# A change to a kernel

A Trainium2 kernel in raw Bass. Each change is traced through the code before it is run; then its result is given, and at the end why.

## The inputs

The reference program's inputs, by name, type and shape:

~~~text
x: float32 [8, 64, 256, 256]
L0_conv_gn_w: float32 [64]
L0_conv_gn_b: float32 [64]
L0_conv_gate_w: float32 [64, 64]
L0_conv_gate_b: float32 [64]
L0_conv_upd_w: float32 [64, 64]
L0_conv_upd_b: float32 [64]
L1_conv_norm1_w: float32 [64]
L1_conv_norm1_b: float32 [64]
L1_conv_fgn1_w: float32 [64, 2, 3, 3]
L1_conv_fgn1_b: float32 [64]
L1_conv_fgn2_w: float32 [1152, 64, 1, 1]
L1_conv_fgn2_b: float32 [1152]
L1_conv_norm2_w: float32 [64]
L1_conv_norm2_b: float32 [64]
L1_conv_ffn1_w: float32 [128, 64, 1, 1]
L1_conv_ffn1_b: float32 [128]
L1_conv_ffn2_w: float32 [64, 128, 1, 1]
L1_conv_ffn2_b: float32 [64]
~~~

## The kernel

This version passes the check below. Parts that the changes do not touch are left out, as marked.

~~~python
import numpy as np
import concourse.bass as bass
from concourse import mybir
from contextlib import ExitStack
FP32 = mybir.dt.float32
BF16 = mybir.dt.bfloat16
I32 = mybir.dt.int32
ALU = mybir.AluOpType
ACT = mybir.ActivationFunctionType
AX = mybir.AxisListType
C = 64
S = 256
HW = S * S
P = 128
KW = S // 2 + 1
GROUPS = 8
TAPS = 9
PW = KW + 2
TILE = 170
TILES = 20
CHUNK = TILE * TILES
CHUNKS = -(-S * PW // CHUNK)
FLAT_OUT = CHUNK * CHUNKS
HALO = 2 * PW + 2
# ... lines 25 to 27 left out
BLK = 512
BLKS = SPAN // BLK
NCH = S // ROWS
LNJ = SPAN // P
PI = float(np.pi)
PI_BELOW = 3.1415925
class Memory:
    def __init__(self, nc, stack):
        self.nc, self.stack = nc, stack
    def sb(self, name, shape, dt=FP32):
        return self.stack.enter_context(self.nc.sbuf_tensor(name, shape, dt))
    def ps(self, name, shape):
        return self.stack.enter_context(self.nc.psum_tensor(name, shape, FP32))
# ... lines 41 to 44 left out
def group_norm_statistics(nc, x_pairs, n_pairs, cst, d_scale, d_shift):
    span = 4096
    chunks = n_pairs * HW // span
    per = span // BLK
    with ExitStack() as stack:
# ... lines 50 to 60 left out
        shift = m.sb("st_shift", [P, n_pairs])
        eps = m.sb("st_eps", [P, 1])
        ps_mean = m.ps("st_ps_mean", [P, n_pairs])
        ps_var = m.ps("st_ps_var", [P, n_pairs])
        loaded = m.sems("st_loaded")
        counted = m.sems("st_counted")
        consts = m.sem("st_consts")
# ... lines 68 to 72 left out
        with nc.Block() as block:
            @block.sync
            def _(sp):
                sp.dma_start(group_avg[:, :], cst["group_avg"]).then_inc(consts, 16)
                for half in range(2):
                    rows = slice(half * C, half * C + C)
                    sp.dma_start(wb[rows, 0:1], cst["gn_w"]).then_inc(consts, 16)
                    sp.dma_start(wb[rows, 1:2], cst["gn_b"]).then_inc(consts, 16)
                with sp.Fori(0, n_pairs) as a:
                    with sp.Fori(0, HW // span // 2) as i:
                        for s in range(2):
                            sp.wait_ge(counted[s], a * (HW // span // 2) + (i + 1))
                            sp.dma_start(x_in[s][:, :], view[a, i * 2 + s, :, :]).then_inc(loaded[s], 16)
                sp.wait_ge(result_ready, 2)
                sp.dma_start(d_scale, scale[:, :]).then_inc(stored, 16)
                sp.dma_start(d_shift, shift[:, :]).then_inc(stored, 16)
                sp.wait_ge(stored, 32)
            @block.vector
            def _(dve):
                n = [0]
                def link(ins):
                    n[0] += 1
                    ins.then_inc(step, 1)
# ... lines 96 to 99 left out
                with dve.Fori(0, chunks // 2) as i:
                    for s in range(2):
                        dve.wait_ge(loaded[s], i * 16 + 16)
                        for k in range(per):
                            ins = dve.bn_stats(stats[:, bass.ds(i * (2 * per) + (s * per + k), 1), :],
                                               x_in[s][:, k * BLK:(k + 1) * BLK])
                        ins.then_inc(counted[s], 1)
# ... lines 107 to 109 left out
                for a in range(n_pairs):
                    ins = dve.bn_aggr(mv[:, a, :], stats[:, a * each:(a + 1) * each, :])
                link(ins)
# ... lines 113 to 117 left out
                link(dve.tensor_tensor(std[:, :], std[:, :], std[:, :], ALU.mult))
# ... lines 119 to 121 left out
                link(dve.tensor_scalar(scale[:, :], scale[:, :], wb[:, 0:1], None, ALU.mult))
                link(dve.tensor_tensor(shift[:, :], mean_g[:, :], scale[:, :], ALU.mult))
                dve.tensor_scalar(shift[:, :], shift[:, :], -1.0, wb[:, 1:2], ALU.mult, ALU.add).then_inc(result_ready, 2)
# ... lines 125 to 132 left out
            def _(act):
                act.wait_ge(std_ready, 1)
                act.wait_ge(var_ready, 1)
                act.activation(std[:, :], ps_var[:, :], ACT.Sqrt, bias=eps[:, 0:1]).then_inc(std_ready, 1)
def load_layer_norm_constants(eng, cst, center, var_pack, spread, sem):
    eng.dma_start(center[:, :], cst["center"]).then_inc(sem, 16)
    eng.dma_start(var_pack[:, :, :], cst["var_pack"]).then_inc(sem, 16)
    eng.dma_start(spread[:, :, :], cst["spread"]).then_inc(sem, 16)
def gated_scan_layer(nc, x_pairs, n_pairs, cst, d_scale, d_shift, d_y, d_xn):
    with ExitStack() as stack:
# ... lines 143 to 163 left out
        bias = m.sb("sc_bias", [P, 2])
        neg_bias = m.sb("sc_neg_bias", [P, 1])
        scale, shift = m.sb("sc_scale", [P, n_pairs]), m.sb("sc_shift", [P, n_pairs])
# ... lines 167 to 169 left out
        ps_gate = [m.ps(f"sc_ps_gate{i}", [P, BLK]) for i in range(2)]
        ps_upd = [m.ps(f"sc_ps_upd{i}", [P, BLK]) for i in range(2)]
        ps_center = [m.ps(f"sc_ps_center{i}", [P, BLK]) for i in range(2)]
        ps_var = m.ps("sc_ps_var", [P, BLK])
        ps_spread = m.ps("sc_ps_spread", [P, BLK])
        consts, zeroed, made = m.sem("sc_consts"), m.sem("sc_zeroed"), m.sem("sc_made")
# ... lines 176 to 185 left out
        def schedule(eng, start_pair, front, middle, back):
            with eng.Fori(0, n_pairs) as a:
                k0 = a * NCH
                start_pair(a)
                front(a, 0, 0, k0, a * half)
                front(a, 1, 1, k0 + 1, a * half)
                middle(a, 0, 0, k0, a * half)
                with eng.Fori(1, half) as i:
                    for s in range(2):
                        front(a, i * 2 + s, s, k0 + i * 2 + s, a * half + i)
                        back(a, i * 2 + (s - 2), s, k0 + i * 2 + (s - 2), a * half + i - 1)
                        middle(a, i * 2 + (s - 1), 1 - s, k0 + i * 2 + (s - 1),
                               a * half + i - (1 - s))
                back(a, NCH - 2, 0, k0 + NCH - 2, a * half + half - 1)
                middle(a, NCH - 1, 1, k0 + NCH - 1, a * half + half - 1)
                back(a, NCH - 1, 1, k0 + NCH - 1, a * half + half - 1)
        def nothing(*_):
            pass
        cols = lambda t, b: t[:, b * BLK:(b + 1) * BLK]
        row = lambda t, r: t[:, r * S:(r + 1) * S]
# ... lines 206 to 209 left out
        with nc.Block() as block:
            @block.sync
            def _(sp):
                load_layer_norm_constants(sp, cst, center, var_pack, spread, consts)
                sp.dma_start(scale[:, :], d_scale).then_inc(consts, 16)
                sp.dma_start(shift[:, :], d_shift).then_inc(consts, 16)
                sp.wait_ge(zeroed, 1)
                for h in range(2):
                    r = slice(h * C, h * C + C)
                    sp.dma_start(w_raw[r, 0, r], cst["gate_wT"]).then_inc(consts, 16)
                    sp.dma_start(w_raw[r, 1, r], cst["upd_wT"]).then_inc(consts, 16)
                    sp.dma_start(b_raw[r, :], cst["gate_upd_b"]).then_inc(consts, 16)
                    sp.dma_start(ln_wb[r, 0:1], cst["norm1_w"]).then_inc(consts, 16)
                    sp.dma_start(ln_wb[r, 1:2], cst["norm1_b"]).then_inc(consts, 16)
# ... lines 224 to 226 left out
                schedule(sp, nothing, front, nothing, nothing)
# ... lines 228 to 231 left out
            def _(pe):
# ... lines 233 to 236 left out
                def start_pair(a):
                    pe.wait_ge(folded, a + 1)
                    pe.wait_ge(gates_done, a * (NCH * BLKS) + 2)
                    for j in range(2):
                        ins = pe.matmul(ps_gate[0][:, j:j + 1], w_raw[:, j, :], shift_a[:, :], start=True, stop=True)
                    ins.then_inc(bias_mm, 1)
# ... lines 243 to 252 left out
                def middle(a, n, s, k, ks):
# ... lines 254 to 260 left out
                    for j in range(LNJ):
                        ins = pe.matmul(ps_var[0:2 * LNJ, 0:P], var_pack[:, j, :], square[:, j * P:(j + 1) * P],
                                        start=(j == 0), stop=(j == LNJ - 1))
                    ins.then_inc(var_mm, 1)
                def back(a, n, s, k, ks):
                    pe.wait_ge(rstd_done, k + 2)
                    per = BLK // P
                    for b in range(BLKS):
                        pe.wait_ge(normed, k * BLKS + (b + 1))
                        for j in range(per):
                            ins = pe.matmul(ps_spread[:, j * P:(j + 1) * P], spread[:, b * per + j, :], rstd[:, :],
                                            start=True, stop=True)
                        ins.then_inc(spread_mm, 1)
                schedule(pe, start_pair, front, middle, back)
            @block.scalar
            def _(act):
# ... lines 277 to 283 left out
                def front(a, n, s, k, ks):
                    act.wait_ge(row_done, k * ROWS + ROWS)
                    act.wait_ge(fed, k + 1)
                    for b in range(BLKS):
                        act.wait_ge(gate_mm, k * BLKS + (b + 2))
                        act.activation(cols(gate[s], b), ps_gate[b % 2][:, :], ACT.Sigmoid, bias=bias[:, 0:1])
                        act.activation(cols(keep[s], b), ps_gate[b % 2][:, :], ACT.Sigmoid, bias=neg_bias[:, 0:1],
                                       scale=-1.0).then_inc(gates_done, 1)
                def middle(a, n, s, k, ks):
                    for b in range(BLKS):
# ... lines 294 to 297 left out
                        act.activation(cols(centered[s], b), ps_center[b % 2][:, :], ACT.Identity,
# ... lines 299 to 301 left out
                    act.activation(std[:, :], ps_var[0:2 * LNJ, 0:P], ACT.Sqrt,
                                   bias=eps[0:2 * LNJ, 0:1]).then_inc(std_done, 1)
                    act.wait_ge(y_done, k + 3)
                    act.dma_start(y_v[a, n, :, :], y[s][:, :]).then_inc(y_stored[s], 16)
                def back(a, n, s, k, ks):
                    act.wait_ge(normed, k * BLKS + (BLKS + 1))
                    act.activation(xn[s][:, :], xn[s][:, :], ACT.Identity, bias=ln_wb[:, 1:2]).then_inc(xn_done, 1)
                    act.wait_ge(xn_done, k + 1)
                    act.dma_start(xn_v[a, n, :, :], xn[s][:, :]).then_inc(xn_stored[s], 16)
                schedule(act, start_pair, front, middle, back)
            @block.gpsimd
            def _(pool):
# ... lines 314 to 317 left out
                def front(a, n, s, k, ks):
                    pool.wait_ge(scanned, k + 2)
                    pool.wait_ge(row_done, k * ROWS + 2 * ROWS)
                    pool.tensor_tensor(feed[:, :], keep[s][:, :], across[:, :], ALU.mult).then_inc(fed, 1)
# ... lines 322 to 325 left out
                schedule(pool, nothing, front, nothing, nothing)
            @block.vector
            def _(dve):
# ... lines 329 to 337 left out
                def start_pair(a):
# ... lines 339 to 343 left out
                    dve.tensor_copy(scale_a[:, :], scale[:, bass.ds(a, 1)]).then_inc(fold_step, 1)
                    dve.wait_ge(fold_step, a * 3 + 2)
                    dve.tensor_copy(shift_a[:, :], shift[:, bass.ds(a, 1)])
                    dve.tensor_scalar(w_fold[:, :, :], w_raw[:, :, :], scale_a[:, 0:1], None,
                                      ALU.mult).then_inc(folded, 1)
                    dve.wait_ge(row_done, a * (NCH * ROWS) + 2 * ROWS)
                    dve.wait_ge(y_done, a * NCH + 2)
                    dve.memset(row(down[1], ROWS - 1), 0.0).then_inc(fold_step, 1)
                    dve.wait_ge(bias_mm, a + 1)
                    dve.tensor_tensor(bias[:, :], b_raw[:, :], ps_gate[0][:, 0:2], ALU.add).then_inc(fold_step, 1)
                    dve.wait_ge(fold_step, a * 3 + 4)
                    dve.tensor_scalar(neg_bias[:, :], bias[:, 0:1], -1.0, None, ALU.mult).then_inc(bias_ready, 1)
                def front(a, n, s, k, ks):
                    for b in range(BLKS):
# ... lines 358 to 361 left out
                        dve.scalar_tensor_tensor(cols(drive, b), ps_upd[b % 2][:, :], bias[:, 1:2], cols(keep[s], b),
                                                 ALU.add, ALU.mult).then_inc(driven, 1)
                    dve.wait_ge(driven, k * BLKS + (BLKS + 2))
                    dve.wait_ge(fed, k + 2)
                    for r in range(ROWS):
                        ins = dve.tensor_tensor_scan(row(across, r), row(gate[s], r), row(drive, r), 0.0,
                                                     ALU.mult, ALU.add)
                    ins.then_inc(scanned, 1)
                def height_scan(a, n, s, k, ks):
                    dve.wait_ge(fed, k + 3)
                    dve.wait_ge(y_done, k + 1)
                    for r in range(ROWS):
                        above = row(down[1 - s], ROWS - 1) if r == 0 else row(down[s], r - 1)
                        dve.wait_ge(row_done, k * ROWS + (2 * ROWS + r))
                        dve.tensor_tensor(row_part[:, :], row(gate[s], r), above, ALU.mult).then_inc(row_mult, 1)
                        dve.wait_ge(row_mult, k * ROWS + (r + 1))
                        dve.tensor_tensor(row(down[s], r), row_part[:, :], row(feed, r), ALU.add).then_inc(row_done, 1)
# ... lines 379 to 382 left out
                def back(a, n, s, k, ks):
                    dve.wait_ge(xn_stored[s], ks * 16 + 16)
                    for b in range(BLKS):
                        dve.wait_ge(spread_mm, k * BLKS + (b + 2))
                        dve.tensor_tensor(cols(xn[s], b), cols(centered[s], b), ps_spread[:, :],
                                          ALU.mult).then_inc(normed, 1)
                with dve.Fori(0, n_pairs) as a:
# ... lines 390 to 395 left out
                    with dve.Fori(1, half) as i:
# ... lines 397 to 404 left out
def constant_tables():
# ... lines 406 to 415 left out
    part = 2.0 * np.pi * np.outer(kw, n) / S
    twice = np.where(kw == 0, 1.0, 2.0)[:, None]
    from_re = twice * np.cos(part)
    from_im = -twice * np.sin(part)
# ... lines 420 to 429 left out
    tables = {
        "forward": tiles(forward), "inverse_h": tiles(inverse_h), "inverse_w": inverse_w,
        "center": center, "var_pack": var_pack, "spread": spread, "group_avg": group_avg,
        "group_of": (q[:, None] // 2 == q[None, :C]) * 1.0, "neg_identity": -np.eye(P),
# ... lines 434 to 439 left out
def forward_spectrum(nc, d_xn, n_images, cst, d_mp):
    n_batches = n_images * C // BATCH
    with ExitStack() as stack:
# ... lines 443 to 451 left out
        mag = [m.sb(f"fs_mag{s}", [P, BATCH, 2, PW]) for s in range(2)]
        phase = [m.sb(f"fs_phase{s}", [P, BATCH, 2, PW]) for s in range(2)]
        tail = FLAT_IN - (S + 1) * PW
        zeros = m.sb("fs_zeros", [P, tail])
        tiny = m.sb("fs_tiny", [P, 2])
        ps_col = [m.ps(f"fs_ps_col{i}", [P, 2, BLK]) for i in range(2)]
        ps_spec = [m.ps(f"fs_ps_spec{i}", [P, 2, BLK]) for i in range(2)]
        consts, zeroed, border = m.sem("fs_consts"), m.sem("fs_zeroed"), m.sem("fs_border")
# ... lines 460 to 469 left out
        rows_v = d_mp[:, :, PW:PW + S * PW].rearrange("g (n l) (t p w) -> g n t p l w", l=BATCH, p=P, w=PW)
# ... lines 471 to 477 left out
        def schedule(eng, batch):
            batch(0, 0, None)
            with eng.Fori(0, n_batches // 2 - 1) as i:
                batch(i * 2 + 1, 1, (i * 2, 0, i))
                batch(i * 2 + 2, 0, (i * 2 + 1, 1, i))
            i = n_batches // 2 - 1
            batch(i * 2 + 1, 1, (i * 2, 0, i))
        last = (n_batches - 1, 1, n_batches // 2 - 1)
        with nc.Block() as block:
            @block.sync
            def _(sp):
                sp.dma_start(forward[:, :, :, :], cst["forward"]).then_inc(consts, 16)
                sp.wait_ge(zeroed, 1)
                with sp.Fori(0, n_border) as j:
                    sp.dma_start(border_v[j, :, 0:PW], zeros[0:C, 0:PW]).then_inc(border, 16)
                    sp.dma_start(border_v[j, :, (S + 1) * PW:FLAT_IN], zeros[0:C, :]).then_inc(border, 16)
                with sp.Fori(0, n_batches) as b:
# ... lines 495 to 500 left out
            def _(pe):
# ... lines 502 to 504 left out
                def along_height(b, c):
# ... lines 506 to 510 left out
                    for wt in range(2):
                        for t in range(2):
                            ins = pe.matmul(ps_col[c % 2][:, wt, 0:2 * KW],
                                            x_in[c // LOAD][:, t, c % LOAD, wt * P:wt * P + P],
                                            forward[:, t, 0, :], start=(t == 0), stop=(t == 1))
                    ins.then_inc(col_mm, 1)
                def along_width(k, c):
# ... lines 518 to 521 left out
                    for kt in range(2):
                        for wt in range(2):
                            for ri in range(2):
                                left = z[:, wt, ri * KW:ri * KW + P] if kt == 0 else mirrored[c % 2][:, wt, ri, :]
                                ins = pe.matmul(ps_spec[c % 2][:, kt, 0:2 * KW], left,
                                                forward[:, wt, 0 if ri == 0 else 1 + kt, :],
                                                start=(wt == 0 and ri == 0), stop=(wt == 1 and ri == 1))
                    ins.then_inc(spec_mm, 1)
# ... lines 530 to 534 left out
                schedule(pe, batch)
                along_width(n_batches * BATCH - 1, BATCH - 1)
            @block.scalar
            def _(act):
# ... lines 539 to 547 left out
                def copy_spectrum(k, c, s, n):
# ... lines 549 to 551 left out
                    act.activation(spec[s][:, c, :, :], ps_spec[c % 2][:, :, 0:2 * KW], ACT.Identity,
                                   bias=tiny[:, 1:2]).then_inc(spec_copied, 1)
                def polar(step, n, s, ns):
# ... lines 555 to 560 left out
                    elif step == 1:
                        act.wait_ge(summed, n + 1)
                        act.activation(work_b[:, :, :], work_a[:, :, :], ACT.Sqrt).then_inc(rooted, 1)
                    elif step == 3:
# ... lines 565 to 570 left out
                        act.activation(inner(mag[s]), work_b[:, :, :], ACT.Identity, bias=tiny[:, 0:1]).then_inc(mag_done, 1)
                    elif step == 5:
# ... lines 573 to 575 left out
                    elif step == 7:
                        act.wait_ge(mag_done, n + 1)
                        act.wait_ge(phase_done, n + 2)
                        for g, plane in enumerate((mag[s], phase[s])):
                            for t in range(2):
                                act.dma_start(rows_v[g, n, t, :, :, :], plane[:, :, t, :]).then_inc(stored[s], 16)
# ... lines 582 to 588 left out
                schedule(act, batch)
                copy_spectrum(n_batches * BATCH - 1, BATCH - 1, 1, n_batches - 1)
                for c in range(BATCH):
                    polar(c, *last)
# ... lines 593 to 595 left out
            def _(pool):
# ... lines 597 to 602 left out
                def polar(n, s):
# ... lines 604 to 606 left out
                    pool.tensor_tensor(work_a[:, :, :], work_a[:, :, :], re_im(s)[1], ALU.mult).then_inc(ratio, 1)
                with pool.Fori(0, n_batches // 2) as i:
# ... lines 609 to 611 left out
            def _(dve):
# ... lines 613 to 615 left out
                def mirror(k, c):
                    dve.wait_ge(col_copied, k + 3)
                    dve.wait_ge(spec_mm, k + 1)
                    for ri in range(2):
                        first = ri * KW
                        ins = dve.tensor_copy(mirrored[c % 2][:, :, ri, :],
                                              by_col[c % 2][:, :, first + 1:first + KW][:, :, ::-1])
                    ins.then_inc(col_mirrored, 1)
                def polar(step, n, s, ns):
# ... lines 625 to 632 left out
                        dve.scalar_tensor_tensor(work_a[:, :, :], work_c[:, :, :], 1e-18, work_b[:, :, :],
                                                 ALU.max, ALU.add).then_inc(divisor, 1)
                    elif step == 3:
                        dve.wait_ge(divisor, n + 1)
                        dve.tensor_scalar(work_c[:, :, :], re, 0.0, PI, ALU.is_lt, ALU.mult).then_inc(half_turn, 1)
                        dve.wait_ge(half_turn, n * 2 + 1)
                        c_int = work_c[:, :, :].bitcast(I32)
                        dve.scalar_tensor_tensor(c_int, im.bitcast(I32), SIGN, c_int,
                                                 ALU.bitwise_and, ALU.bitwise_or).then_inc(half_turn, 1)
                    elif step == 6:
                        dve.wait_ge(angle, n + 1)
                        b_int = work_b[:, :, :].bitcast(I32)
                        dve.scalar_tensor_tensor(b_int, re.bitcast(I32), SIGN, b_int,
                                                 ALU.bitwise_and, ALU.bitwise_xor).then_inc(signed, 1)
                        dve.wait_ge(signed, n + 1)
                        dve.wait_ge(half_turn, n * 2 + 2)
                        dve.wait_ge(stored[s], ns * 64 + 16)
                        dve.scalar_tensor_tensor(inner(phase[s]), work_b[:, :, :], 2.0, work_c[:, :, :],
                                                 ALU.mult, ALU.add).then_inc(phase_done, 1)
                def batch(n, s, former):
                    for c in range(BATCH):
                        mirror(n * BATCH + c, c)
                        if former:
                            polar(c, *former)
                schedule(dve, batch)
                for c in range(BATCH):
                    polar(c, *last)
def dynamic_filter(nc, d_mp, n_images, cst, d_f):
# ... lines 661 to 667 stand in the diff
        hidden = m.sb("df_hidden", [C + 1, 2 * CHUNK])
        sums = m.sb("df_sums", [P, 2, 2 * CHUNK])
        turned = m.sb("df_turned", [P, CHUNK])
        terms = [m.sb(f"df_terms{t}", [P, 2, TAPS, TILE]) for t in range(2)]
        partial = [m.sb(f"df_partial{t}", [P, 2, 4, TILE]) for t in range(2)]
# ... lines 673 to 686 stand in the diff
        logit_mm, max_done, shifted = m.sem("df_logit_mm"), m.sem("df_max_done"), m.sem("df_shifted")
        exped, window_used, halved = m.sem("df_exped"), m.sem("df_window_used"), m.sem("df_halved")
        sum_step, sum_done = m.sem("df_sum_step"), m.sem("df_sum_done")
        log_taken, log_seen, inverted = m.sem("df_log_taken"), m.sem("df_log_seen"), m.sem("df_inverted")
        divided, filtered, quarter_step = m.sem("df_divided"), m.sem("df_filtered"), m.sem("df_quarter_step")
        trig_done, result_done, stored = m.sem("df_trig_done"), m.sem("df_result_done"), m.sem("df_stored")
# ... lines 693 to 711 stand in the diff
            chunk(N - 1, False, True)
            for seg in range(len(segments)):
                between(N - 1, seg)
        def nothing(*_):
            pass
# ... lines 717 to 723 stand in the diff
                sp.dma_start(filter_w[C:C + 1, :, :], cst["fgn2_bT"]).then_inc(consts, 16)
                sp.dma_start(neg_identity32[:, :], cst["neg_identity"]).then_inc(consts, 16)
                sp.sem_inc(stored, 16)
                def load(n):
                    sp.wait_ge(loaded, n * 32)
                    for g in range(2):
                        sp.dma_start(plane[g * C:g * C + C, bass.ds(n % 3 * WIN, WIN)],
                                     d_mp[g, bass.ds(n // CHUNKS * C, C), bass.ds(n % CHUNKS * CHUNK, WIN)]
                                     ).then_inc(loaded, 16)
                def store(n):
                    sp.wait_ge(result_done, n + 2)
                    sp.wait_ge(stored, n * 32 + 16)
                    for g in range(2):
                        sp.dma_start(d_f[g, bass.ds(n // CHUNKS * C, C), bass.ds(n % CHUNKS * CHUNK, CHUNK)],
                                     turned[g * C:g * C + C, :]).then_inc(stored, 16)
                for n in range(3):
                    load(n)
                sp.wait_ge(window_used, TILES + 2)
                load(3)
                with sp.Fori(1, N - 3) as n:
                    sp.wait_ge(window_used, n * TILES + (TILES + 2))
                    load(n + 3)
                    store(n - 1)
                with sp.Fori(N - 3, N + 1) as n:
                    store(n - 1)
# ... lines 749 to 768 stand in the diff
                                        filter_w[:, tap, :], hidden[:, bass.ds(n % 2 * CHUNK + at(it, t), TILE)],
                                        start=(tap % 3 == 0), stop=False, skip_group_check=True)
                    ins.then_inc(logit_mm, 1)
                    if not last:
                        convolve(n + 1, it, t)
                    pe.wait_ge(max_done, T + 1)
                    for b in range(3):
                        ins = pe.matmul(ps_logit[t][:, b, 0:T3], neg_identity[:, :],
# ... lines 777 to 783 stand in the diff
            @block.scalar
# ... lines 785 to 808 stand in the diff
                        w = sums[:, 0, bass.ds(base, CHUNK)]
                        act.wait_ge(sum_done, n * TILES + (TILES + 2))
                        act.activation(w, w, ACT.Ln).then_inc(log_taken, 1)
                        act.wait_ge(log_taken, n + 1)
                        act.sem_inc(log_seen, 1)
                        act.activation(w, w, ACT.Exp, scale=-1.0).then_inc(inverted, 1)
                    elif seg == 2:
                        theta = sums[C:P, 1, bass.ds(base, CHUNK)]
                        act.wait_ge(filtered, n + 1)
                        act.wait_ge(stored, n * 32 + 16)
                        act.activation(turned[0:C, :], theta, ACT.Abs).then_inc(quarter_step, 1)
                        act.activation(turned[C:P, :], theta, ACT.Sin).then_inc(quarter_step, 1)
                        act.wait_ge(quarter_step, n * 3 + 1)
                        act.activation(turned[0:C, :], turned[0:C, :], ACT.Sin, bias=quarter[0:C, 0:1],
# ... lines 823 to 841 stand in the diff
                    pool.wait_ge(sum_done, T + 1)
                    pool.tensor_tensor(acc[:, 0, :, :], w[:, 0, 0:4, :], w[:, 0, 4:8, :], ALU.add).then_inc(sum_step, 1)
                    pool.wait_ge(sum_step, T * 3 + 1)
                    pool.wait_ge(halved, T + 1)
                    pool.tensor_tensor(acc[:, :, 0:2, :], acc[:, :, 0:2, :], acc[:, :, 2:4, :], ALU.add).then_inc(sum_step, 1)
                    pool.wait_ge(sum_step, T * 3 + 2)
                    pool.tensor_tensor(acc[:, :, 0, :], acc[:, :, 0, :], acc[:, :, 1, :], ALU.add).then_inc(sum_step, 1)
                    pool.wait_ge(result_done, n)
                    pool.wait_ge(sum_step, T * 3 + 3)
                    pool.tensor_tensor(sums[:, :, bass.ds(n % 2 * CHUNK + at(it, t), TILE)], acc[:, :, 0, :],
                                       w[:, :, 8, :], ALU.add).then_inc(sum_done, 1)
                schedule(pool, tile_step, nothing, nothing)
            @block.vector
            def _(dve):
                dve.sem_inc(window_used, 2)
# ... lines 857 to 872 stand in the diff
                    first = plane[:, bass.ds(n % 3 * WIN + at(it, t), TILE)]
                    window = bass.AP(tensor=first.tensor, offset=first.offset,
                                     ap=[list(first.ap[0]), [PW, 3], [1, 3], [1, TILE]])
                    w = terms[t]
                    dve.wait_ge(sum_done, T + 1)
                    dve.wait_ge(exped, T + 3)
                    dve.tensor_tensor(w[:, 1, :, :].rearrange("p (a b) q -> p a b q", a=3),
                                      w[:, 0, :, :].rearrange("p (a b) q -> p a b q", a=3), window,
                                      ALU.mult).then_inc(window_used, 1)
                    dve.wait_ge(window_used, T + 3)
                    dve.tensor_tensor(partial[t][:, 1, :, :], w[:, 1, 0:4, :], w[:, 1, 4:8, :], ALU.add).then_inc(halved, 1)
                def between(n, seg):
                    base = n % 2 * CHUNK
                    whole = sums[:, 1, bass.ds(base, CHUNK)]
                    if seg == 1:
                        dve.wait_ge(inverted, n + 1)
                        dve.tensor_tensor(whole, whole, sums[:, 0, bass.ds(base, CHUNK)], ALU.mult).then_inc(divided, 1)
                        theta = sums[C:P, 1, bass.ds(base, CHUNK)]
                        dve.wait_ge(divided, n + 2)
                        dve.tensor_scalar(theta, theta, PI_BELOW, -PI_BELOW, ALU.min, ALU.max).then_inc(filtered, 1)
                    elif seg == 3:
                        dve.wait_ge(trig_done, n + 1)
                        dve.tensor_tensor(turned[:, :], turned[:, :], whole, ALU.mult).then_inc(result_done, 1)
                find_max(0, 0)
                schedule(dve, tile_step, between, nothing)
def inverse_spectrum(nc, d_f, n_images, cst, d_x):
    n_batches = n_images * C // LOAD
    with ExitStack() as stack:
# ... lines 901 to 908 left out
        ps_re = m.ps("is_ps_re", [P, LOAD, S])
        ps_im = m.ps("is_ps_im", [P, LOAD, S])
        ps_x = m.ps("is_ps_x", [P, LOAD, 2, S])
        consts, loaded, stored = m.sem("is_consts"), m.sems("is_loaded"), m.sems("is_stored")
        re_mm, re_copied, fixed_step, fixed = m.sem("is_re_mm"), m.sem("is_re_copied"), m.sem("is_fixed_step"), m.sem("is_fixed")
        im_mm, im_copied, x_mm, x_copied = m.sem("is_im_mm"), m.sem("is_im_copied"), m.sem("is_x_mm"), m.sem("is_x_copied")
        f_v = d_f[:, :, 0:S * PW].rearrange("g (n l) (t p w) -> g n t p l w", l=LOAD, p=P, w=PW)
        x_v = d_x.rearrange("(n l) (t p) w -> n t p l w", l=LOAD, p=P)
        def schedule(eng, real, imaginary, image_of):
            real(0, 0, 0)
            with eng.Fori(0, n_batches // 2 - 1) as i:
                for s in range(2):
                    imaginary(i * 2 + s, s, i)
                    real(i * 2 + (s + 1), 1 - s, i + s)
                    image_of(i * 2 + s, s, i)
            i = n_batches // 2 - 1
            imaginary(i * 2, 0, i)
            real(i * 2 + 1, 1, i)
            image_of(i * 2, 0, i)
            imaginary(i * 2 + 1, 1, i)
            image_of(i * 2 + 1, 1, i)
        def nothing(*_):
            pass
        with nc.Block() as block:
            @block.sync
            def _(sp):
                sp.dma_start(inverse_h[:, :, :, :], cst["inverse_h"]).then_inc(consts, 16)
                sp.dma_start(inverse_w[:, :, :], cst["inverse_w"]).then_inc(consts, 16)
                def load(n, s, ns):
                    sp.wait_ge(im_mm, n * 2)
                    for g, part in enumerate((f_re, f_im)):
                        for t in range(2):
                            sp.dma_start(part[s][:, t, :, :], f_v[g, n, t, :, :, 0:KW]).then_inc(loaded[s], 16)
# ... lines 942 to 945 left out
                schedule(sp, load, nothing, store)
# ... lines 947 to 949 left out
            def _(pe):
                pe.sem_inc(im_mm, 4)
                pe.wait_ge(consts, 32)
                def along_height(n, s, out, tables, copied, signal):
                    for c in range(LOAD):
                        if c % 2 == 0:
                            pe.wait_ge(copied, n * 2 + (c // 2 + 1))
                        for t in range(2):
                            for ri, part in enumerate((f_re, f_im)):
                                ins = pe.matmul(out[:, c, :], part[s][:, t, c, 0:P], inverse_h[:, t, tables[ri], :],
                                                start=(t == 0 and ri == 0), stop=(t == 1 and ri == 1))
                        if c % 2:
                            ins.then_inc(signal, 1)
                def real_part(n, s, ns):
                    pe.wait_ge(loaded[s], ns * 64 + 64)
# ... lines 965 to 968 left out
                def along_width(n, s, ns):
                    for c in range(LOAD):
# ... lines 971 to 973 left out
                        for t in range(2):
                            for ri, part in enumerate((col_re, col_im)):
                                ins = pe.matmul(ps_x[:, c, t, :], part[s][:, c, t * P:t * P + P], inverse_w[:, ri, :],
                                                start=(ri == 0), stop=(ri == 1))
                        ins.then_inc(x_mm, 1)
                schedule(pe, real_part, imaginary_part, along_width)
            @block.scalar
            def _(act):
# ... lines 982 to 993 left out
                schedule(act, copy_re, copy_im, nothing)
            @block.vector
            def _(dve):
# ... lines 997 to 999 left out
                def fix(n, s, ns):
                    dve.wait_ge(re_mm, n * 2 + 2)
                    dve.tensor_copy(f_im[s][:, :, :, 0], f_re[s][:, :, :, KW - 1])
                    dve.tensor_scalar(f_re[s][:, :, :, 0], f_im[s][:, :, :, KW - 1], -1.0, None, ALU.mult).then_inc(fixed, 1)
# ... lines 1004 to 1008 left out
                schedule(dve, fix, nothing, copy_x)
def feed_forward(nc, d_y, d_x, n_pairs, cst, out_pairs):
    N = n_pairs * NCH
    with ExitStack() as stack:
# ... lines 1013 to 1019 left out
        normed = [m.sb(f"ff_normed{i}", [P, BLK]) for i in range(2)]
        hidden = [m.sb(f"ff_hidden{i}", [P, 2, BLK]) for i in range(2)]
# ... lines 1022 to 1030 left out
        ps_center = [m.ps(f"ff_ps_center{i}", [P, BLK]) for i in range(2)]
        ps_var = m.ps("ff_ps_var", [P, BLK])
        ps_spread = m.ps("ff_ps_spread", [P, BLK])
        ps_hidden = [m.ps(f"ff_ps_hidden{i}", [P, BLK]) for i in range(2)]
        ps_out = [m.ps(f"ff_ps_out{i}", [P, BLK]) for i in range(2)]
        consts, prepared, bias_mm = m.sem("ff_consts"), m.sem("ff_prepared"), m.sem("ff_bias_mm")
        loaded, stored = m.sems("ff_loaded"), m.sems("ff_stored")
# ... lines 1038 to 1042 left out
        cols = lambda t, b: t[:, b * BLK:(b + 1) * BLK]
# ... lines 1044 to 1047 left out
        def schedule(eng, opening, back, closing):
            opening(0, 0, 0)
            closing(0, 0, 0)
            with eng.Fori(0, N // 2 - 1) as i:
                for s in (1, 0):
                    k = i * 2 + (2 - s)
                    ks = i + (1 - s)
                    opening(k, s, ks)
                    back(i * 2 + (1 - s), 1 - s, i)
                    closing(k, s, ks)
            opening(N - 1, 1, N // 2 - 1)
            back(N - 2, 0, N // 2 - 1)
            closing(N - 1, 1, N // 2 - 1)
            back(N - 1, 1, N // 2 - 1)
        def nothing(*_):
            pass
        with nc.Block() as block:
            @block.sync
            def _(sp):
                load_layer_norm_constants(sp, cst, center, var_pack, spread, consts)
                sp.dma_start(w2[:, :], cst["ffn2_wT"]).then_inc(consts, 16)
                sp.dma_start(b1_raw[:, :], cst["ffn1_b"]).then_inc(consts, 16)
                for h in range(2):
                    r = slice(h * C, h * C + C)
                    sp.dma_start(w1_raw[r, :], cst["ffn1_wT"]).then_inc(consts, 16)
                    sp.dma_start(b2[r, :], cst["ffn2_b"]).then_inc(consts, 16)
                    sp.dma_start(ln_wb[r, 0:1], cst["norm2_w"]).then_inc(consts, 16)
                sp.dma_start(ln_wb[0:C, 1:2], cst["norm2_b"]).then_inc(consts, 16)
                def load(k, s, ks):
                    sp.wait_ge(added, k + 1)
                    sp.dma_start(y[s][:, :], y_v[k // NCH, k % NCH, :, :]).then_inc(loaded[s], 16)
                    sp.dma_start(x[s][:, :], x_v[k // NCH, k % NCH, :, :]).then_inc(loaded[s], 16)
                schedule(sp, load, nothing, nothing)
# ... lines 1081 to 1083 left out
            def _(pool):
                pool.sem_inc(added, 2)
                def add(k, s, ks):
                    pool.wait_ge(loaded[s], ks * 32 + 32)
                    pool.wait_ge(out_done, k * BLKS)
                    pool.tensor_tensor(x1[s][:, :], y[s][:, :], x[s][:, :], ALU.add).then_inc(added, 1)
                schedule(pool, add, nothing, nothing)
            @block.tensor
            def _(pe):
# ... lines 1093 to 1103 left out
                def variance(k, s, ks):
                    pe.wait_ge(squared, k * BLKS + (BLKS + 2))
                    pe.wait_ge(std_done, k)
                    for j in range(LNJ):
                        ins = pe.matmul(ps_var[0:2 * LNJ, 0:P], var_pack[:, j, :], square[:, j * P:(j + 1) * P],
                                        start=(j == 0), stop=(j == LNJ - 1))
                    ins.then_inc(var_mm, 1)
                def network(k, s, ks):
                    per = BLK // P
                    pe.wait_ge(rstd_done, k + 1)
                    for step in range(BLKS + 2):
                        b = step
                        if b < BLKS:
                            pe.wait_ge(norm_done, k * BLKS + (b + 1))
                            for j in range(per):
                                ins = pe.matmul(ps_spread[:, j * P:(j + 1) * P], spread[:, b * per + j, :], rstd[:, :],
                                                start=True, stop=True)
                            ins.then_inc(spread_mm, 1)
# ... lines 1122 to 1130 left out
                        if b >= 0:
                            pe.wait_ge(out_done, k * BLKS + (b + 3))
                            for i in range(2):
                                r = slice(i * C, i * C + C)
                                pe.wait_ge(gelu_done, k * (2 * BLKS) + (2 * b + i + 3))
                                pe.matmul(ps_out[b % 2][r, :], w2[:, :], hidden[b % 2][:, i, :], start=True,
                                          stop=True).then_inc(second_mm, 1)
                schedule(pe, centre, network, variance)
            @block.scalar
            def _(act):
# ... lines 1141 to 1150 left out
                def deviation(k, s, ks):
                    act.wait_ge(var_mm, k + 1)
                    act.wait_ge(rstd_done, k)
                    act.activation(std[:, :], ps_var[0:2 * LNJ, 0:P], ACT.Sqrt,
                                   bias=eps[0:2 * LNJ, 0:1]).then_inc(std_done, 1)
                def gelus(k, s, ks):
                    for b in range(BLKS):
                        for i in range(2):
                            act.wait_ge(first_mm, k * (2 * BLKS) + (2 * b + i + 4))
                            act.wait_ge(second_mm, k * (2 * BLKS) + (2 * b + i + 1))
                            act.activation(hidden[b % 2][:, i, :], ps_hidden[i][:, :], ACT.Gelu,
                                           bias=b1[:, 0:1]).then_inc(gelu_done, 1)
                    act.wait_ge(out_done, k * BLKS + 2 * BLKS)
                    act.dma_start(out_v[k // NCH, k % NCH, :, :], result[s][:, :]).then_inc(stored[s], 16)
                schedule(act, squares, gelus, deviation)
            @block.vector
            def _(dve):
# ... lines 1168 to 1173 left out
                dve.tensor_scalar(w1[:, :], w1_raw[:, :], ln_wb[:, 0:1], None, ALU.mult).then_inc(prepared, 1)
# ... lines 1175 to 1180 left out
                def norms(k, s, ks):
                    dve.wait_ge(stored[s], ks * 16 + 16)
                    for step in range(BLKS + 2):
                        b = step
                        if b < BLKS:
                            dve.wait_ge(first_mm, k * (2 * BLKS) + (2 * b + 1))
                            dve.wait_ge(spread_mm, k * BLKS + (b + 1))
                            dve.tensor_tensor(normed[b % 2][:, :], cols(centered[s], b), ps_spread[:, :],
                                              ALU.mult).then_inc(norm_done, 1)
# ... lines 1190 to 1194 left out
                schedule(dve, nothing, norms, reciprocals)
# ... lines 1196 to 1214 left out
def lay_out(inputs):
    g = {k: np.asarray(v) for k, v in inputs.items()}
    column = lambda v: v.reshape(-1, 1)
    return {
# ... lines 1219 to 1223 left out
        "fgn1_w": g["L1_conv_fgn1_w"].reshape(2 * C, TAPS),
        "fgn1_b": column(g["L1_conv_fgn1_b"]),
        "fgn2_wT": g["L1_conv_fgn2_w"].reshape(2 * C, TAPS, C).transpose(2, 1, 0),
        "fgn2_bT": g["L1_conv_fgn2_b"].reshape(1, 2 * C, TAPS).transpose(0, 2, 1),
# ... lines 1228 to 1242 left out
~~~

## The check

Each version is built for the chip and then run in the instruction-level simulator with its race detector on. The run must end, and the outputs must be finite and agree with the reference within bounds. A version can fail by a data race, a semaphore race, a deadlock, NaN or inf, wrong values, a read of memory that it has not written, or a refusal by the build. The simulator fills memory that was never written with NaN and refuses most reads of bytes that still belong to an earlier tile.

## Change 1, to the kernel above

~~~diff
--- before.py
+++ after.py
@@ -661,7 +661,9 @@
     WIN = CHUNK + HALO
     N = n_images * CHUNKS
     T3 = 3 * TILE
-    segments = [(0, 3), (3, 6), (6, 8), (8, TILES // 2)]
+    STEPS = TILES // 2
+    segments = [(0, 3), (3, 6), (6, 8), (8, STEPS)]
+    parts = [0, 8, STEPS]
     with ExitStack() as stack:
         m = Memory(nc, stack)
         plane = m.sb("df_plane", [P, 3 * WIN])
@@ -673,14 +675,14 @@
         largest = [m.sb(f"df_largest{t}", [P, TILE], BF16) for t in range(2)]
         group_of = m.sb("df_group_of", [P, C])
         conv_taps = m.sb("df_conv_taps", [P, TAPS])
-        conv_w = m.sb("df_conv_w", [P, TAPS, C])
-        conv_b = m.sb("df_conv_b", [C, 1])
+        conv_w = m.sb("df_conv_w", [P, 3, 4, 2, C])
+        conv_b = m.sb("df_conv_b", [P, 1])
         filter_w = m.sb("df_filter_w", [C + 1, TAPS, P])
         neg_identity32 = m.sb("df_neg_identity32", [P, P])
         neg_identity = m.sb("df_neg_identity", [P, P], BF16)
         quarter = m.sb("df_quarter", [P, 1])
         ps_logit = [m.ps(f"df_ps_logit{t}", [P, 3, BLK]) for t in range(2)]
-        ps_conv = [m.ps(f"df_ps_conv{t}", [P, BLK]) for t in range(2)]
+        ps_conv = m.ps("df_ps_conv", [P, BLK])
         consts, prepared, ones_set = m.sem("df_consts"), m.sem("df_prepared"), m.sem("df_ones_set")
         loaded = m.sem("df_loaded")
         conv_mm, conv_copied, activated = m.sem("df_conv_mm"), m.sem("df_conv_copied"), m.sem("df_activated")
@@ -693,19 +695,19 @@
         tile_of = lambda n, it, t: n * TILES + it * 2 + t
         at = lambda it, t: it * (2 * TILE) + t * TILE
         logits = lambda t: ps_logit[t][:, :, 0:T3]
-        def schedule(eng, tile_step, between, end_chunk):
+        def schedule(eng, tile_step, between, after):
             def chunk(n, first, last):
                 for seg, (lo, hi) in enumerate(segments):
                     final = last and seg == len(segments) - 1
                     with eng.Fori(lo, hi - final) as it:
                         for t in range(2):
-                            tile_step(n, it, t, last, False)
+                            tile_step(n, it, t, seg, last, False)
                     if final:
                         for t in range(2):
-                            tile_step(n, hi - 1, t, last, t == 1)
+                            tile_step(n, hi - 1, t, seg, last, t == 1)
+                    after(n, seg, last)
                     if not first:
                         between(n - 1, seg)
-                end_chunk(n, last)
             chunk(0, True, False)
             with eng.Fori(1, N - 1) as n:
                 chunk(n, False, False)
@@ -717,7 +719,8 @@
         with nc.Block() as block:
             @block.sync
             def _(sp):
-                sp.dma_start(conv_b[:, :], cst["fgn1_b"]).then_inc(consts, 16)
+                for h in range(2):
+                    sp.dma_start(conv_b[h * C:h * C + C, :], cst["fgn1_b"]).then_inc(consts, 16)
                 sp.dma_start(conv_taps[:, :], cst["fgn1_w"]).then_inc(consts, 16)
                 sp.dma_start(group_of[:, :], cst["group_of"]).then_inc(consts, 16)
                 sp.dma_start(filter_w[0:C, :, :], cst["fgn2_wT"]).then_inc(consts, 16)
@@ -749,20 +752,22 @@
                 sp.wait_ge(stored, N * 32 + 16)
             @block.tensor
             def _(pe):
-                pe.wait_ge(consts, 6 * 16)
+                pe.wait_ge(consts, 7 * 16)
                 pe.wait_ge(prepared, 2)
                 pe.wait_ge(ones_set, 1)
                 def convolve(n, it, t):
-                    pe.wait_ge(loaded, n * 32 + 32)
-                    pe.wait_ge(conv_copied, tile_of(n, it, t) + 1)
-                    for tap in range(TAPS):
-                        window = n % 3 * WIN + at(it, t) + (tap // 3 * PW + tap % 3)
-                        ins = pe.matmul(ps_conv[t][0:C, 0:TILE], conv_w[:, tap, :], plane[:, bass.ds(window, TILE)],
-                                        start=(tap == 0), stop=(tap == TAPS - 1))
-                    ins.then_inc(conv_mm, 1)
-                def tile_step(n, it, t, last, very_last):
+                    if t == 0:
+                        pe.wait_ge(loaded, n * 32 + 32)
+                        pe.wait_ge(conv_copied, n * STEPS * 2 + (it * 2 + 2))
+                    for shift in range(t * 6, t * 6 + 6):
+                        window = n % 3 * WIN + at(it, 0) + (shift // 4 * PW + shift % 4)
+                        ins = pe.matmul(ps_conv[:, 0:TILE], conv_w[:, shift // 4, shift % 4, :, :],
+                                        plane[:, bass.ds(window, TILE, 2)], start=(shift == 0), stop=(shift == 11))
+                    if t == 1:
+                        ins.then_inc(conv_mm, 1)
+                def tile_step(n, it, t, seg, last, very_last):
                     T = tile_of(n, it, t)
-                    pe.wait_ge(activated, n + 1)
+                    pe.wait_ge(activated, n * 2 + (1 + (seg == len(segments) - 1)))
                     pe.wait_ge(exped, T + 1)
                     for tap in range(TAPS):
                         ins = pe.matmul(ps_logit[t][:, tap // 3, tap % 3 * TILE:tap % 3 * TILE + TILE],
@@ -777,7 +782,7 @@
                                         largest[t][:, :].unsqueeze(1).to_broadcast([P, 3, TILE]),
                                         start=False, stop=True, skip_group_check=True)
                     ins.then_inc(shifted, 1)
-                with pe.Fori(0, TILES // 2) as it:
+                with pe.Fori(0, STEPS) as it:
                     for t in range(2):
                         convolve(0, it, t)
                 schedule(pe, tile_step, nothing, nothing)
@@ -785,24 +790,27 @@
             def _(act):
                 act.sem_inc(conv_copied, 2)
                 act.sem_inc(exped, 2)
-                act.wait_ge(consts, 6 * 16)
+                act.wait_ge(consts, 7 * 16)
                 act.wait_ge(prepared, 2)
-                def copy_conv(n, it, t):
-                    act.wait_ge(conv_mm, tile_of(n, it, t) + 1)
-                    act.activation(hidden[0:C, bass.ds(n % 2 * CHUNK + at(it, t), TILE)], ps_conv[t][0:C, 0:TILE],
-                                   ACT.Identity, bias=conv_b[:, 0:1]).then_inc(conv_copied, 1)
-                def activate(n):
-                    act.wait_ge(conv_copied, n * TILES + (TILES + 2))
-                    h = hidden[0:C, bass.ds(n % 2 * CHUNK, CHUNK)]
+                def copy_conv(n, it):
+                    act.wait_ge(conv_mm, n * STEPS + (it + 1))
+                    for odd in range(2):
+                        act.activation(hidden[0:C, bass.ds(n % 2 * CHUNK + (it * (2 * TILE) + odd), TILE, 2)],
+                                       ps_conv[odd * C:odd * C + C, 0:TILE],
+                                       ACT.Identity, bias=conv_b[odd * C:odd * C + C, 0:1]).then_inc(conv_copied, 1)
+                def activate(n, part):
+                    lo, hi = parts[part], parts[part + 1]
+                    act.wait_ge(conv_copied, n * STEPS * 2 + (hi * 2 + 2))
+                    h = hidden[0:C, bass.ds(n % 2 * CHUNK + lo * 2 * TILE, (hi - lo) * 2 * TILE)]
                     act.activation(h, h, ACT.Gelu).then_inc(activated, 1)
-                def tile_step(n, it, t, last, very_last):
+                def tile_step(n, it, t, seg, last, very_last):
                     T = tile_of(n, it, t)
                     act.wait_ge(sum_done, T + 1)
                     act.wait_ge(shifted, T + 1)
                     act.activation(terms[t][:, 0, :, :].rearrange("p (b c) q -> p b (c q)", b=3), logits(t),
                                    ACT.Exp).then_inc(exped, 1)
-                    if not last:
-                        copy_conv(n + 1, it, t)
+                    if not last and t:
+                        copy_conv(n + 1, it)
                 def between(n, seg):
                     base = n % 2 * CHUNK
                     if seg == 0:
@@ -823,19 +831,20 @@
                                        scale=-1.0).then_inc(quarter_step, 1)
                         act.wait_ge(quarter_step, n * 3 + 2)
                         act.activation(theta, sums[0:C, 1, bass.ds(base, CHUNK)], ACT.Copy).then_inc(trig_done, 1)
-                def end_chunk(n, last):
-                    if not last:
-                        activate(n + 1)
-                with act.Fori(0, TILES // 2) as it:
-                    for t in range(2):
-                        copy_conv(0, it, t)
-                activate(0)
-                schedule(act, tile_step, between, end_chunk)
+                def after(n, seg, last):
+                    if seg == 0:
+                        activate(n, 1)
+                    elif seg == len(segments) - 2 and not last:
+                        activate(n + 1, 0)
+                with act.Fori(0, STEPS) as it:
+                    copy_conv(0, it)
+                activate(0, 0)
+                schedule(act, tile_step, between, after)
             @block.gpsimd
             def _(pool):
                 pool.memset(hidden[C:C + 1, :], 1.0).then_inc(ones_set, 1)
                 pool.sem_inc(sum_done, 2)
-                def tile_step(n, it, t, last, very_last):
+                def tile_step(n, it, t, seg, last, very_last):
                     T = tile_of(n, it, t)
                     w, acc = terms[t], partial[t]
                     pool.wait_ge(exped, T + 3)
@@ -857,16 +866,21 @@
                 dve.sem_inc(divided, 1)
                 dve.sem_inc(result_done, 1)
                 dve.memset(quarter[:, :], PI / 2).then_inc(prepared, 1)
-                dve.wait_ge(consts, 6 * 16)
+                dve.wait_ge(consts, 7 * 16)
                 dve.tensor_copy(neg_identity[:, :], neg_identity32[:, :])
-                for tap in range(TAPS):
-                    ins = dve.tensor_scalar(conv_w[:, tap, :], group_of[:, :], conv_taps[:, tap:tap + 1], None, ALU.mult)
+                for row in range(3):
+                    dve.memset(conv_w[:, row, 3, 0, :], 0.0)
+                    dve.memset(conv_w[:, row, 0, 1, :], 0.0)
+                    for tap in range(3):
+                        for odd in range(2):
+                            ins = dve.tensor_scalar(conv_w[:, row, tap + odd, odd, :], group_of[:, :],
+                                                    conv_taps[:, row * 3 + tap:row * 3 + tap + 1], None, ALU.mult)
                 ins.then_inc(prepared, 1)
                 def find_max(T, t):
                     dve.wait_ge(logit_mm, T + 1)
                     dve.tensor_reduce(largest[t][:, :], logits(t).rearrange("p b (c q) -> p q b c", q=TILE),
                                       AX.XY, ALU.max).then_inc(max_done, 1)
-                def tile_step(n, it, t, last, very_last):
+                def tile_step(n, it, t, seg, last, very_last):
                     T = tile_of(n, it, t)
                     if not very_last:
                         find_max(T + 1, 1 - t)
~~~

### Trace

1. The diff, hunk by hunk.
 - Constants: `STEPS` = 10, `parts = [0, 8, 10]`.
 - Buffers: `conv_w` becomes [P,3,4,2,C], `conv_b` becomes [P,1], and `ps_conv` becomes one [P,BLK] tensor.
 - `schedule`: `tile_step` gains `seg`. `after(n, seg, last)` runs after each segment and replaces `end_chunk`.
 - sync: `conv_b` is loaded by two DMAs.
 - tensor: the `consts` wait changes. `convolve` runs 12 shifts over two tiles, with `conv_mm` once per pair. The `activated` wait changes and the prologue loop uses `STEPS`.
 - scalar: the `consts` wait changes. `copy_conv` does two interleaved copies per pair, and `activate` works in two parts from `after`.
 - gpsimd: signature only.
 - vector: the `consts` wait changes, memsets and 18 scaled copies build `conv_w`, and the signature changes.

2. Space. Per partition, in bytes: `plane` 43968, `hidden` 27200, `sums` 54400, `turned` 13600, `terms` 24480, `partial` 10880, `largest` 680, `group_of` 256, `conv_taps` 36, `conv_w` 24*64*4 = 6144, `conv_b` 4, `filter_w` 4608, the identities 768, `quarter` 4. The sum is 187028, well under about 208 KiB. PSUM goes from 6+2 banks to 6+1.

3. `consts`. The DMAs are `conv_b` twice, `conv_taps`, `group_of`, `filter_w` twice and `neg_identity32`: seven, or 112. All three printed waiters use `7 * 16`, the full total, so no partial count can satisfy them. The two `conv_b` DMAs fill rows 0..63 and 64..127, which covers every bias read.

4. Is every block of `conv_w` written before PE reads it? There are 24 blocks (row, shift, odd). The memsets write (row,3,0) and (row,0,1), 6 blocks. The scaled copies write shift `tap + odd`: shifts 0..2 for odd 0 and 1..3 for odd 1, 18 blocks. All are covered and disjoint, so no DVE instruction in the run reads or overwrites another's result. The last one increments `prepared`. ScalarE and VectorE queues are strict FIFO by the Trainium skill's PSUM page, and the earlier writes stand ahead in that queue. The `quarter` memset supplies the other increment, so `prepared` reaches 2.

5. Is the arithmetic the same convolution? Column q of shift s reads pixel `at(it,0) + 2q + s%4` in row s//4. The even output 2q needs offsets 0..2, with weights tap = s%4 and zero at 3. The odd output 2q+1 needs offsets 1..3, with weights tap = s%4-1 and zero at 0. The column index `row * 3 + tap` matches the old tap numbering. The stationary block is [P,2,C], 128 columns, so output partition = odd*64 + c. The results are copied to `it*340 + odd + 2q`, the pixel's place. Values agree apart from rounding order.

6. Bounds. PW = 131, HALO = 264, WIN = 3664. The last read is 3060 + 262 + 3 + 338 = 3663, inside WIN and equal to the old maximum 3230 + 264 + 169 = 3663. The last write in `hidden` is 3060 + 1 + 338 = 3399, inside CHUNK = 3400. Would start + size*step be taken as the end? For `plane` slot 2 it would be 2*WIN + 3665 and for `hidden` 2*CHUNK + 3401, each one past the tensor. No element is touched there. How the builder bounds a stepped `bass.ds` is not printed, so this remains a small uncertainty.

7. Does splitting the accumulation over t = 0 and t = 1 break it? `start=(shift == 0)` comes in t = 0 and `stop=(shift == 11)` in t = 1. Between them PE writes only `ps_logit` banks and, at tile t = 1, issues `start=(tap % 3 == 0)` there. The PSUM page says a first matmul clears bits only in the bank holding its output, so `ps_conv`'s bits survive. The group always closes in the same loop trip, since both t values stand in one `Fori` body.

8. `conv_mm` and `conv_copied` counts. `convolve(0,0,0)` waits for 2, which `act.sem_inc(conv_copied, 2)` gives. `convolve(0,5,0)` waits for 12: 2 plus two copies for each of its 0..4. `convolve(1,0,0)` waits for 22 = 2 + 20, all of chunk 0. Hence no write to the single bank begins before both earlier reads finish. In return ScalarE waits for `n * STEPS + (it + 1)`: 1 for the first, 11 for chunk 1's first, 20 for its last, exactly one increment per pair. The group's last matmul carries it, and matmuls complete in program order. No PE/ACT overlap exists in that bank.

9. Can the stricter single bank deadlock? At tile (n,it,0) PE waits for copies of pair it-1. ScalarE makes them in its step (it-1, t = 1), after `act.wait_ge(shifted, T + 1)` for that tile and `sum_done`. PE issued that `shifted` before leaving the previous tile, and the conv group was issued earlier still. Pool needs only earlier exps. The remaining dependency is `act.wait_ge(sum_done, T + 1)`, which with the initial 2 asks for tiles up to T-2. No cycle forms. In the prologue PE and ScalarE alternate over ten pairs.

10. `activated` counts. `activate(0, 0)` gives 1. In chunk 0, `after` seg 0 gives 2 and `after` seg 2 gives 3. PE waits for 1 in segs 0..2 and 2 in seg 3; chunk 1 waits for 3 and then 4. In general, part 0 of n is increment 2n+1 and part 1 is 2n+2. Part 0 covers pairs 0..7, exactly segs (0,3), (3,6), (6,8); part 1 covers pairs 8 and 9, seg 3. In the last chunk part 1 still runs, since `if seg == 0` has no `last` test, and part 0 of N is skipped. All increments come from ScalarE in order.

11. Does each Gelu follow its copies? `activate(n+1, 0)` waits for `(n+1)*20 + 18`. After seg 2 the copies total 2 + (n+1)*20 + 16, exactly that. `activate(n, 1)` waits for `n*20 + 22`, all of chunk n, reached in the previous chunk or the prologue. The copies of pairs 8 and 9 that follow part 0 write from 2720 up, beyond part 0's 0..2719. While part 1 runs, PE can read only pairs 0..7, because seg 3 waits for 2n+2.

12. Reuse of the `hidden` halves. `copy_conv(n+1, 0)` overwrites the half used by chunk n-1. It waits for a `conv_mm` issued at tile (n,0,1), after every logit matmul of n-1 on PE. The moved `activate(n+1, 0)` comes later still. Closed by the `conv_mm` wait.

13. `plane` reuse. `load(n + 3)` waits for `window_used` at the last tile of n. That tile's exp needs its logits, and PE issued all convolutions of chunk n one chunk earlier, or in the prologue. Reads at t = 1 rely on the `loaded` wait at t = 0 of the same pair, earlier on the same queue. Closed.

14. Operand legality. ScalarE reads PSUM partitions 64..127 with bias `conv_b` on 64..127 and writes SBUF 0..63; the two start at quadrant boundaries. The output is fp32. The two copies interleave over disjoint 4-byte elements, so neither overwrites the other. The matmul writes 170 fp32 columns, under 512, with a step only in the moving operand. Pool touches no PSUM.

15. Weighing. No count, range or order disagrees. The riskiest new access is the single `ps_conv` bank, closed by `pe.wait_ge(conv_copied, n * STEPS * 2 + (it * 2 + 2))`. The split Gelu is closed by the `activated` wait with its `seg` term. What remains is the builder's treatment of a stepped slice at the tensor's end. The forecast is that the version passes.

Verdict before the run: it passes the check (chance of passing: 87 in 100).

### Result

The version passed the check.

## Why change 1 passed

A near version failed with a data race:

~~~text
PsumBankConflict: PSUM bank conflict (core 0): PE WRITE(df_ps_conv) and the earlier Activation READ(df_ps_conv) both use PSUM bank 6, partitions 64-95, and nothing orders them: the earlier instruction is Activation instruction #4291 and engine PE is only synchronized with Activation instructions through #4290.
Prior Instruction I-5085 : ACT Activation out=[dt.float32@df_hidden_set:R[Activation_tmp_5083][[6800, 64], [2, 170]]] in=[dt.float32@df_ps_conv_set+32768:[[512, 64], [1, 170]], dt.float32@df_conv_b_set+64:[[1, 64], [1, 1]], 1, 0] func=ActivationFunctionType.Identity  update:S[df_conv_copied]++1
[cut]
~~~

From that version to this one:

~~~diff
--- before.py
+++ after.py
@@ -759,5 +759,5 @@
                     if t == 0:
                         pe.wait_ge(loaded, n * 32 + 32)
-                        pe.wait_ge(conv_copied, n * STEPS * 2 + (it * 2 + 1))
+                        pe.wait_ge(conv_copied, n * STEPS * 2 + (it * 2 + 2))
                     for shift in range(t * 6, t * 6 + 6):
                         window = n % 3 * WIN + at(it, 0) + (shift // 4 * PW + shift % 4)
~~~

The riskiest point is the single `ps_conv` bank. The old code alternated `ps_conv[t]` with one copy per tile. The new code has two ScalarE reads per pair, on partitions 0-63 and then 64-127, and each increments `conv_copied`. The next group writes all 128 partitions.

Before pair (n, it) the full count is 2 + 20n + 2it, where the first 2 comes from `act.sem_inc(conv_copied, 2)`. The passing line `pe.wait_ge(conv_copied, n * STEPS * 2 + (it * 2 + 2))` asks for exactly that. In the other direction, `act.wait_ge(conv_mm, n * STEPS + (it + 1))` lets a copy start only after shift 11.

The near version asked for one less, so the even copy alone met the wait. Its message names the odd copy, with input at `df_conv_b_set+64` and partitions 64-95. PE is synchronized only through #4290 while the read is #4291, and both are in bank 6.

The deciding rule comes from the PSUM page and the message: two engines' accesses to one bank and quadrant must be ordered. The pass shows the order holds in the simulator; a chip was not run.

The trace in hindsight. The forecast was right. Step 8 decided it: the waits of 2, 12 and 22 recount as 2 + 20n + 2it, the full number of copies. The near version's `+ 1` is the shortfall that step ruled out. Recomputed and found right: 187028 bytes, the last read at 3663, the last write at 3399, the `activated` thresholds 2n+1 and 2n+2, and the Gelu waits 20n+18 for part 0 and 20n+22 for part 1. Two statements are false, and neither changes the forecast. Step 6 puts the hypothetical end for `hidden` at 2*CHUNK + 3401. The second half starts at `n % 2 * CHUNK` = CHUNK, so that end is CHUNK + 3401, which is one past the tensor's 2*CHUNK. Step 9 says that Pool needs only earlier exps, but Pool also waits for `halved` from VectorE and for `result_done`; the change leaves both waits as they were.

Step 6 left one doubt, resting on a guess about the builder: ends of 2*WIN + 3665 and, corrected, CHUNK + 3401 if it used start plus size times step. The pass settles that the build accepts these slices.

To carry over. When two PSUM buffers are merged into one and its reader is split into several instructions that each increment the semaphore, recount the writer's wait so that it includes the last reader of the previous group, as well as the initial credit.
